# A change to a kernel

A Trainium2 kernel in raw Bass. Each change is traced through the code before it is run; then its result is given, and at the end why.

## The inputs

From the reference program:

~~~python
kernel_name = 'mk_decoder_preln_d1_seqx_r8_08f2de'
~~~

The reference program's inputs, by name, type and shape:

~~~text
x: float32 [16, 128, 256]
ctx_2048: float32 [16, 128, 256]
L0_attn_wq: float32 [256, 256]
L0_attn_bq: float32 [256]
L0_attn_wk: float32 [256, 256]
L0_attn_bk: float32 [256]
L0_attn_wv: float32 [256, 256]
L0_attn_bv: float32 [256]
L0_attn_wo: float32 [256, 256]
L0_attn_bo: float32 [256]
L0_xattn_Wq: float32 [128, 128]
L0_xattn_bq: float32 [128]
L0_xattn_Wk: float32 [128, 128]
L0_xattn_bk: float32 [128]
L0_xattn_Wv: float32 [128, 128]
L0_xattn_bv: float32 [128]
L0_xattn_Wo: float32 [128, 128]
L0_xattn_bo: float32 [128]
L0_ffn_Wr: float32 [32, 256]
L0_ffn_br: float32 [32]
L0_ffn_W1: float32 [32, 128, 256]
L0_ffn_W2: float32 [32, 256, 128]
L0_ffn_Ws1: float32 [256, 256]
L0_ffn_Ws2: float32 [256, 256]
~~~

## The kernel

This version passes the check below. Parts that the changes do not touch are left out, as marked.

~~~python
from contextlib import ExitStack
import concourse.bass as bass
from concourse import mybir
F32 = mybir.dt.float32
F32R = mybir.dt.float32r
BF16 = mybir.dt.bfloat16
ALU = mybir.AluOpType
ACT = mybir.ActivationFunctionType
AX = mybir.AxisListType
P = 128
EPS = 1e-5
ROUTED_SCALE = 2.5
FIRST, LAST = 4, 16
STAGES = ("SA", "SB", "X1", "X2", "R")
SLOTS = """
p1 0, ln3a, ln1a
x2c 0, p1 1, ln3b, ln1b
x2c 1, p1 2, x3T
x2c 2, x2c 3, p1 3, xT
x2c 4, mT, logits
x2c 5, x1c 0, xpv 0, qk
x2c 6, x1c 1, gates 0
# ... lines 23 to 36 left out
SCRIPT = [s.strip() for line in SLOTS.strip().splitlines() for s in line.split(",")]
SCORES, EXPS = ("p1", "x1c"), ("p2", "x2c")
STAGE_OF = {"p1": "SB", "p2": "SB", "mT": "SB", "pv": "SB", "norm": "SB", "attnT": "SB", "wo": "SB", "ln2a": "SB",
# ... lines 40 to 42 left out
def decoder_layer(nc, x, ctx_in, wqkv, qk_bias, v_bias, wo, bo, xw, xqk_bias, xv_bias, xbo, wr, br, experts, eye,
                  out, gates_dram):
    B, T, D = x.shape
    H = 16
    HD = D // H
    XH = T // H
    E = wr.shape[2]
    NE = experts.shape[0]
    SCALE = float(D) ** -0.5
    XSCALE = float(T) ** -0.5
    NX = D // P
    assert T == P and D == 2 * P and 3 * 2 * HD == 96 and 3 * 4 * XH == 96 and NE % 2 == 0
    class Turn:
        def __init__(self, pair, parity):
            self.it = pair * 2 + parity
            self.pair = pair
            self.parity = parity
        def batch(self, stage, back=0):
            return self.it - (STAGES.index(stage) + back)
        def side(self, stage):
            return (self.parity + STAGES.index(stage)) % 2
        def earlier_on_side(self, stage):
            return self.pair + (self.parity - STAGES.index(stage)) // 2
        def has(self, stage):
            return not isinstance(self.it, int) or 0 <= self.batch(stage) < B
        def steps(self):
            for s in SCRIPT:
                name, _, n = s.partition(" ")
                if self.has(STAGE_OF[name]):
                    yield name, int(n or 0)
    def turns(eng):
        for it in range(FIRST):
            yield Turn(it // 2, it % 2)
        with eng.Fori(FIRST // 2, LAST // 2) as pair:
            yield Turn(pair, 0)
            yield Turn(pair, 1)
        for it in range(LAST, B + len(STAGES) - 1):
            yield Turn(it // 2, it % 2)
    def ring(turn, kinds, step, n):
        def each(it):
            return sum(1 for s in SCRIPT if s.split()[0] in kinds and 0 <= it - STAGES.index(STAGE_OF[s.split()[0]]) < B)
        if isinstance(turn.it, int):
            before = sum(each(it) for it in range(turn.it))
        else:
            before = (turn.it - FIRST) * each(FIRST) + sum(each(it) for it in range(FIRST))
        within = [s for s in turn.steps() if s[0] in kinds].index((step, n))
        return within % 2, before + within + 1
    with ExitStack() as stack:
        def sb(name, shape, dt=F32):
            return stack.enter_context(nc.sbuf_tensor(name, shape, dt))
        def sem(name):
            return stack.enter_context(nc.semaphore(name))
# ... lines 95 to 112 left out
        xn = [sb(f"xn{i}", [P, D]) for i in range(3)]
        exponents = sb("exponents", [P, E + 1])
        xnT = sb("xnT", [P, 2, T])
        qk_full = sb("qk_full", [P, 4, T])
        qk_hi = sb("qk_hi", [P, 4, T])
        qk_lo = sb("qk_lo", [P, 4, T])
        Q3 = [sb(f"Q3_{i}", [98, 8, 2, T]) for i in range(2)]
        K3 = [sb(f"K3_{i}", [98, 8, T]) for i in range(2)]
        V1 = [sb(f"V1_{i}", [P, H, 32]) for i in range(2)]
        negmax = sb("negmax", [P, H])
        max_hi = sb("max_hi", [H, T])
        max_lo = sb("max_lo", [H, T])
        probs = sb("probs", [P, H, T])
        pv_sb = sb("pv_sb", [P, 4, T])
        rsum = sb("rsum", [P, H])
        attn = sb("attn", [P, D])
        attnT = sb("attnT", [P, 2, T])
        x_bo = sb("x_bo", [P, D])
        xqk_full = sb("xqk_full", [P, 2, D])
        xqk_hi = sb("xqk_hi", [P, 2, D])
        xqk_lo = sb("xqk_lo", [P, 2, D])
        XQ3 = [sb(f"XQ3_{i}", [98, 4, 4, D]) for i in range(2)]
        XK3 = [sb(f"XK3_{i}", [98, 4, D]) for i in range(2)]
        XV1 = [sb(f"XV1_{i}", [P, NX, H, 32]) for i in range(2)]
        xnegmax = sb("xnegmax", [P, NX, H])
        xmax_hi = sb("xmax_hi", [H, D])
        xmax_lo = sb("xmax_lo", [H, D])
        xprobs = sb("xprobs", [P, NX, H, D])
        xpv_sb = sb("xpv_sb", [P, 4, D])
# ... lines 142 to 145 left out
        x3T = sb("x3T", [P, 2, B * T])
# ... lines 147 to 165 left out
        inv_total = sb("inv_total", [P, 1])
        gates = sb("gates", [P, E])
        root_gates = sb("root_gates", [P, E])
        gatesT = sb("gatesT", [E, T])
        w_sb = [sb(f"w_sb{i}", [P, 4, P]) for i in range(2)]
        groot = [probs[:, 8 * i:8 * i + 8, :].rearrange("p (a h) t -> p a (h t)", a=2) for i in range(2)]
        act1 = [xprobs[:, 0, 2 * i:2 * i + 2, :].rearrange("p a t -> p (a t)") for i in range(4)]
        act2 = [xprobs[:, 1, 2 * i:2 * i + 2, :].rearrange("p a t -> p (a t)") for i in range(4)]
        zeros = sb("zeros", [P, 512], BF16)
        ones = sb("ones", [64, (NE - E) * B * T // 64])
        bank = [stack.enter_context(nc.psum_tensor(f"bank{i}", [P, 512], F32)) for i in range(8)]
        score_ring, exp_ring, pv_bank, A, Bk = bank[0:2], bank[2:4], bank[4:6], bank[6], bank[7]
        loaded_w, loaded_x, loaded_ctx = sem("loaded_w"), sem("loaded_x"), [sem("loaded_ctx0"), sem("loaded_ctx1")]
        cleared, consts_set, pool_consts = sem("cleared"), sem("consts_set"), sem("pool_consts")
# ... lines 180 to 185 left out
        exps_in, exps_done = sem("exps_in"), sem("exps_done")
# ... lines 187 to 191 left out
        pv_in, pv_copied, norm_in = sem("pv_in"), sem("pv_copied"), sem("norm_in")
# ... lines 193 to 198 left out
        xpv_in = sem("xpv_in")
# ... lines 200 to 202 left out
        x3T_in, x3T_now_done, x3T_kept = sem("x3T_in"), sem("x3T_now_done"), sem("x3T_kept")
        logits_in, logits_done, neg_exp_done = sem("logits_in"), sem("logits_done"), sem("neg_exp_done")
        gate_steps = sem("gate_steps")
        root_done, gT_in, gatesT_done, gates_stored = sem("root_done"), sem("gT_in"), sem("gatesT_done"), sem("gates_stored")
        GATE_STEPS = 19
        GATE_PARTS = (0, 4, 8, 11, 14, 16)
        ones_stored = sem("ones_stored")
        passed = sem("passed")
        w_loaded = [sem("w_loaded0"), sem("w_loaded1")]
        groot_loaded = [sem("groot_loaded0"), sem("groot_loaded1")]
        hidden_in, act1_done, act2_done, expert_added = sem("hidden_in"), sem("act1_done"), sem("act2_done"), sem("expert_added")
        half_in, half_added, out_stored = sem("half_in"), sem("half_added"), sem("out_stored")
        def after(eng, s, batch, n=1, k=0, by=1):
            if isinstance(batch, int) and batch < 0:
                return
            eng.wait_ge(s, (batch * n + k + 1) * by)
        def after_alone(eng, s, batch, n=1, k=0, by=1):
            if isinstance(batch, int):
                after(eng, s, batch, n, k, by)
            else:
                after(eng, s, batch, n, k, by)
                eng.sem_inc(passed, 1)
        A_USES = [("x3T", x3T_now_done, 1, 0), ("xT", xnT_done, 1, 0), ("v", v_done, 1, 0),
                  ("norm", attn_done, 1, 0), ("wo", x1_done, 1, 0), ("xnorm0", xattn_done, 2, 0), ("gT", gatesT_done, 1, 0),
                  ("xattnT", xattnT_done, 1, 0), ("xv", xv_done, 1, 0)]
        B_USES = [("mT", max_lo_done, 1, 0), ("logits", logits_done, 1, 0), ("qk", qk_full_done, 1, 0),
# ... lines 229 to 232 left out
        def bank_free(eng, turn, uses, name):
            at = [u[0] for u in uses].index(name)
            order = [(u, 0) for u in reversed(uses[:at])] + [(u, 1) for u in reversed(uses)]
            for (use, s, n, k), back in order:
                b = turn.batch(STAGE_OF[use.rstrip("01")], back)
                if not isinstance(b, int) or 0 <= b < B:
                    after(eng, s, b, n, k)
                    return
        block = stack.enter_context(nc.Block())
        @block.sync
        def _(sp):
            for dst, src in ((xres[:, 0, :], x[0]), (eye_sb[:], eye)):
                sp.dma_start(dst, src).then_inc(loaded_x, 16)
            for dst, src in ((wqkv_sb[:], wqkv), (qkb_sb[:], qk_bias), (vb_sb[:], v_bias), (wo_sb[:], wo), (bo_sb[:], bo),
                             (xw_sb[:], xw), (xqkb_sb[:], xqk_bias), (xvb_sb[:], xv_bias), (xbo_sb[:], xbo), (wr_sb[:], wr),
                             (br_sb[:], br), (xres[:, 1:B, :], x[1:B].rearrange("b t d -> t b d"))):
                sp.dma_start(dst, src).then_inc(loaded_w, 16)
            for i in range(2):
                sp.dma_start(ctx_sb[i][:], ctx_in[i]).then_inc(loaded_ctx[i], 16)
            sp.wait_ge(consts_set, 1)
            for turn in turns(sp):
                for name, n in turn.steps():
                    b, side = turn.batch(STAGE_OF[name]), turn.side(STAGE_OF[name])
                    if name == "qk":
                        after_alone(sp, qk_hi_done, b)
                        after_alone(sp, qk_lo_done, b)
                        after_alone(sp, pv_in, b - 2)
                        for c, qs in enumerate((qk_hi, qk_hi, qk_lo)):
                            for odd in range(2):
                                r = 32 * c + 16 * odd
                                sp.dma_start(Q3[side][r:r + 16, :, odd, :], qs[:, odd, :]).then_inc(q_placed, 16)
                    elif name == "xqk":
                        after_alone(sp, xqk_hi_done, b)
                        after_alone(sp, xqk_lo_done, b)
                        after_alone(sp, xpv_in, b - 2, 4, 3)
                        for c, qs in enumerate((xqk_hi, xqk_hi, xqk_lo)):
                            for hh in range(4):
                                r = 32 * c + 8 * hh
                                sp.dma_start(XQ3[side][r:r + 8, :, hh, :],
                                             qs[32 * hh:32 * hh + 32, 0, :]).then_inc(xq_placed, 16)
                    elif name == "xv" and not (isinstance(b, int) and b + 2 >= B):
                        after_alone(sp, xv_in, b)
                        sp.dma_start(ctx_sb[side][:], ctx_in[b + 2]).then_inc(loaded_ctx[side], 16)
                    elif name == "gT":
                        after_alone(sp, gatesT_done, b)
                        sp.dma_start(gates_dram[0:E, bass.ds(b * T, T)], gatesT[:]).then_inc(gates_stored, 16)
            sp.wait_ge(gates_stored, B * 16)
            sp.wait_ge(ones_stored, 16)
            def load(j, half, it):
                for side in range(2):
                    if not (isinstance(it, int) and it == 0):
                        sp.wait_ge(expert_added, it * 4 - 2 + 2 * side)
                    sp.dma_start(w_sb[side][:], experts[j * 2 + side]).then_inc(w_loaded[side], 16)
                    row = gates_dram[bass.ds(j * 2 + side, 1), 1024 * half:1024 * half + 1024]
                    sp.dma_start(probs[:, 8 * side:8 * side + 8, :].rearrange("p h t -> p (h t)"),
                                 row.to_broadcast([P, 1024])).then_inc(groot_loaded[side], 16)
            load(0, 0, 0)
            with sp.Fori(1, NE // 2) as j:
                load(j, 0, j)
            with sp.Fori(0, NE // 2) as j:
                load(j, 1, j + NE // 2)
            for half in range(2):
                for t in range(8):
                    i = 8 * half + t
                    sp.wait_ge(half_added, i + 1)
                    sp.dma_start(out[i], xres[:, i, :]).then_inc(out_stored, 16)
            sp.wait_ge(out_stored, 16 * B)
        @block.gpsimd
        def _(pool):
            nc.gpsimd.memset(exponents[:, 0:E], 0.5)
            nc.gpsimd.memset(exponents[:, E:E + 1], -0.5)
            nc.gpsimd.memset(ones[:], 1.0).then_inc(pool_consts, 1)
            pool.wait_ge(pool_consts, 1)
            pool.dma_start(gates_dram[E:NE, :].rearrange("e (a t) -> (e a) t", a=64 // (NE - E)), ones[:]).then_inc(ones_stored, 16)
            for turn in turns(pool):
                for name, n in turn.steps():
                    b, side = turn.batch(STAGE_OF[name]), turn.side(STAGE_OF[name])
                    if name in ("ln1a", "ln2a", "ln3a"):
                        i = int(name[2]) - 1
                        after_alone(pool, mv_done[i], b)
                        nc.gpsimd.tensor_scalar(var_eps[i][:], mean_var[i][:, 1:2], EPS, None, ALU.add).then_inc(ve_done[i], 1)
                        after(pool, ve_done[i], b)
                        nc.gpsimd.tensor_tensor(rstd[i][:], var_eps[i][:], exponents[:, E:E + 1],
                                                ALU.pow).then_inc(rstd_done[i], 1)
                    elif name == "qk":
                        after(pool, qk_hi_done, b)
                        after(pool, q_placed, b - 1, 6, 5, 16)
                        after(pool, k_placed, b - 1, 6, 5, 16)
                        nc.gpsimd.tensor_tensor(qk_lo[:].bitcast(F32R), qk_full[:], qk_hi[:], ALU.subtract).then_inc(qk_lo_done, 1)
                        after_alone(pool, qk_lo_done, b)
                        after_alone(pool, pv_in, b - 2)
                        for c, ks in enumerate((qk_hi, qk_lo, qk_hi)):
                            for odd in range(2):
                                r = 32 * c + 16 * odd
                                pool.dma_start(K3[side][r:r + 16, :, :], ks[:, 2 + odd, :]).then_inc(k_placed, 16)
                    elif name == "p2" and n == 0:
                        if isinstance(b, int):
                            pool.wait_ge(loaded_w, 12 * 16)
                        after(pool, x1_done, b - 1)
                        nc.gpsimd.tensor_tensor(x_bo[:], xres[:, b, :], bo_sb[:], ALU.add).then_inc(x_bo_done, 1)
                    elif name == "xqk":
                        after(pool, xqk_hi_done, b)
                        after(pool, xq_placed, b - 1, 12, 11, 16)
                        after(pool, xk_placed, b - 1, 3, 2, 16)
                        nc.gpsimd.tensor_tensor(xqk_lo[:].bitcast(F32R), xqk_full[:], xqk_hi[:],
                                                ALU.subtract).then_inc(xqk_lo_done, 1)
                        after_alone(pool, xqk_lo_done, b)
                        after_alone(pool, xpv_in, b - 2, 4, 3)
                        for c, ks in enumerate((xqk_hi, xqk_lo, xqk_hi)):
                            pool.dma_start(XK3[side][32 * c:32 * c + 32, :, :], ks[:, 1, :]).then_inc(xk_placed, 16)
                    elif name == "x3T":
                        after(pool, x3T_now_done, b)
                        nc.gpsimd.tensor_copy(x3T[:, :, bass.ds(b * T, T)], x3T_now[:]).then_inc(x3T_kept, 1)
                    elif name == "gates" and n == 5:
                        after(pool, gate_steps, b, GATE_STEPS, GATE_STEPS - 1)
                        after(pool, gT_in, b - 1)
                        nc.gpsimd.tensor_tensor(root_gates[:], gates[:], exponents[:, 0:E], ALU.pow).then_inc(root_done, 1)
        @block.scalar
        def _(act):
            nc.scalar.preload_act_table(ACT.Exp)
            for turn in turns(act):
                for name, n in turn.steps():
                    b, side = turn.batch(STAGE_OF[name]), turn.side(STAGE_OF[name])
                    if name == "xT":
                        after(act, xT_in, b)
                        after(act, v_in, b - 1)
                        nc.scalar.copy(xnT[:], A[:, 0:2 * T].rearrange("p (c t) -> p c t", c=2)).then_inc(xnT_done, 1)
                    elif name == "qk":
                        after(act, qk_full_done, b)
                        after(act, qk_lo_done, b - 1)
                        after(act, q_placed, b - 1, 6, 5, 16)
                        after(act, k_placed, b - 1, 6, 5, 16)
                        nc.scalar.copy(qk_hi[:].bitcast(F32R), qk_full[:]).then_inc(qk_hi_done, 1)
                    elif name == "v":
                        after(act, v_in, b)
                        after(act, pv_in, b - 2)
                        act.wait_ge(consts_set, 1)
                        nc.scalar.copy(V1[side][:, :, 0:HD], A[:, 0:D].rearrange("p (h d) -> p h d", h=H)).then_inc(v_done, 1)
                    elif name == "mT":
                        after(act, mT_in, b)
                        after(act, max_placed, b - 1, 2, 1, 16)
                        nc.scalar.copy(max_hi[:].bitcast(F32R), Bk[0:H, 0:T]).then_inc(max_hi_done, 1)
                        after(act, max_hi_done, b)
                        act.dma_start(Q3[side][96:97], max_hi[:]).then_inc(max_placed, 16)
                        after(act, max_lo_done, b)
                        act.dma_start(Q3[side][97:98], max_lo[:]).then_inc(max_placed, 16)
                    elif name == "p2":
                        slot, k = ring(turn, EXPS, name, n)
# ... lines 381 to 409 left out
                    elif name == "xmT":
                        after(act, xmT_in, b)
                        after(act, xmax_placed, b - 1, 2, 1, 16)
                        nc.scalar.copy(xmax_hi[:].bitcast(F32R), Bk[0:H, 0:D]).then_inc(xmax_hi_done, 1)
                        after(act, xmax_hi_done, b)
                        act.dma_start(XQ3[side][96:97], xmax_hi[:]).then_inc(xmax_placed, 16)
                        after(act, xmax_lo_done, b)
                        act.dma_start(XQ3[side][97:98], xmax_lo[:]).then_inc(xmax_placed, 16)
                    elif name == "xattnT":
                        after(act, xattnT_in, b)
# ... lines 420 to 426 left out
                    elif name == "x3T":
                        after(act, x3T_in, b)
                        after(act, x3T_kept, b - 1)
                        after(act, logits_in, b - 1)
                        nc.scalar.copy(x3T_now[:], A[:, 0:2 * T].rearrange("p (c t) -> p c t", c=2)).then_inc(x3T_now_done, 1)
                    elif name == "logits":
                        after(act, logits_done, b)
                        nc.scalar.activation(neg_exp[:], logits[:], ACT.Exp, scale=-1.0).then_inc(neg_exp_done, 1)
                    elif name == "gT":
                        after(act, gT_in, b)
                        after(act, gates_stored, b - 1, 1, 0, 16)
                        nc.scalar.copy(gatesT[:], A[0:E, 0:T]).then_inc(gatesT_done, 1)
            def squares(it):
                for u in range(4):
                    act.wait_ge(act1_done, it * 4 + u + 1)
                    if not (isinstance(it, int) and it == 0):
                        act.wait_ge(expert_added, it * 4 + u - 3)
                    nc.scalar.activation(act2[u], act1[u], ACT.Square).then_inc(act2_done, 1)
            squares(0)
            with act.Fori(1, NE) as it:
                squares(it)
        @block.vector
        def _(dve):
            nc.vector.memset(zeros[:], 0.0)
            for i in range(2):
                nc.vector.memset(Q3[i][:], 0.0)
# ... lines 453 to 466 left out
            def norm_stats(i, b):
                after_alone(dve, st_done[i], b - 1)
                nc.vector.bn_stats(stats[i][:], xres[:, b, :]).then_inc(st_done[i], 1)
                after_alone(dve, st_done[i], b)
                nc.vector.bn_aggr(mean_var[i][:], stats[i][:]).then_inc(mv_done[i], 1)
            def norm_rows(i, b):
                after(dve, rstd_done[i], b)
                nc.vector.tensor_scalar(xn[i][:], xres[:, b, :], mean_var[i][:, 0:1], rstd[i][:], ALU.subtract,
                                        ALU.mult).then_inc(xn_done[i], 1)
            def choose_experts(b, part):
                taken = [GATE_PARTS[part]]
                def step(ins, alone=False):
                    taken[0] += 1
                    ins.then_inc(gate_steps, 1)
                    (after_alone if alone else after)(dve, gate_steps, b, GATE_STEPS, taken[0] - 1)
                if part == 0:
                    after(dve, neg_exp_done, b)
                    step(nc.vector.tensor_scalar(one_plus[:], neg_exp[:], 1.0, None, ALU.add))
                    step(nc.vector.reciprocal(sig[:], one_plus[:]))
                    sg = sig[:].rearrange("p (g a c) -> p g a c", g=8, a=2)
                    nc.vector.tensor_tensor(pair_max[:], sg[:, :, :, 0], sg[:, :, :, 1], ALU.max).then_inc(gate_steps, 1)
                    nc.vector.tensor_tensor(pair_min[:], sg[:, :, :, 0], sg[:, :, :, 1], ALU.min).then_inc(gate_steps, 1)
                    taken[0] += 2
                elif part == 1:
                    after(dve, gate_steps, b, GATE_STEPS, 3)
                    nc.vector.tensor_tensor(top1[:], pair_max[:, :, 0], pair_max[:, :, 1], ALU.max).then_inc(gate_steps, 1)
                    nc.vector.tensor_tensor(top2a[:], pair_max[:, :, 0], pair_max[:, :, 1], ALU.min).then_inc(gate_steps, 1)
                    taken[0] += 2
                    step(nc.vector.tensor_tensor(top2b[:], pair_min[:, :, 0], pair_min[:, :, 1], ALU.max))
                    nc.vector.tensor_tensor(top2[:], top2a[:], top2b[:], ALU.max).then_inc(gate_steps, 1)
                    taken[0] += 1
                elif part == 2:
                    after(dve, gate_steps, b, GATE_STEPS, 7)
                    step(nc.vector.tensor_tensor(group_w[:, 4:12], top1[:], top2[:], ALU.add), alone=True)
                    step(nc.vector.max(top_groups[:], group_w[:]), alone=True)
                    nc.vector.match_replace(groups_marked[:], top_groups[:], group_w[:], -1.0).then_inc(gate_steps, 1)
                    taken[0] += 1
                elif part == 3:
                    after(dve, gate_steps, b, GATE_STEPS, 10)
                    step(nc.vector.scalar_tensor_tensor(
                        out=masked[:, 2:2 + E].rearrange("p (g a) -> p g a", g=8),
                        in0=groups_marked[:, 4:12].unsqueeze(2).to_broadcast([P, 8, 4]), scalar=-1.0,
                        in1=sig[:].rearrange("p (g a) -> p g a", g=8), op0=ALU.is_equal, op1=ALU.mult), alone=True)
                    step(nc.vector.max(top_experts[:], masked[:]), alone=True)
                    nc.vector.match_replace(experts_marked[:], top_experts[:], masked[:], -1.0).then_inc(gate_steps, 1)
                    taken[0] += 1
                elif part == 4:
                    after(dve, gate_steps, b, GATE_STEPS, 13)
                    step(nc.vector.scalar_tensor_tensor(out=chosen[:], in0=experts_marked[:, 2:2 + E], scalar=-1.0,
                                                        in1=sig[:], op0=ALU.is_equal, op1=ALU.mult))
                    nc.vector.tensor_reduce(total[:], chosen[:], AX.X, ALU.add).then_inc(gate_steps, 1)
                    taken[0] += 1
                else:
                    after(dve, gate_steps, b, GATE_STEPS, 15)
                    step(nc.vector.tensor_scalar(total_eps[:], total[:], 1e-20, None, ALU.add))
                    step(nc.vector.reciprocal(inv_total[:], total_eps[:]))
                    after(dve, root_done, b - 1)
                    nc.vector.tensor_scalar(gates[:], chosen[:], inv_total[:], ROUTED_SCALE, ALU.mult,
                                            ALU.mult).then_inc(gate_steps, 1)
                    taken[0] += 1
                assert taken[0] == (GATE_PARTS + (GATE_STEPS,))[part + 1]
# ... lines 528 to 611 left out
                    elif name == "logits":
                        after(dve, logits_in, b)
                        after(dve, neg_exp_done, b - 1)
                        nc.vector.tensor_tensor(logits[:], Bk[:, 0:E], br_sb[:], ALU.add).then_inc(logits_done, 1)
                    elif name == "gates":
                        choose_experts(b, n)
            def gated_relus(it):
                for u in range(4):
                    side, blk = u // 2, u % 2
                    if blk == 0:
                        dve.wait_ge(groot_loaded[side], (it + 1) * 16)
                    dve.wait_ge(hidden_in, it * 4 + u + 1)
                    if not (isinstance(it, int) and it == 0):
                        dve.wait_ge(act2_done, it * 4 + u - 3)
                    nc.vector.scalar_tensor_tensor(out=act1[u], in0=bank[4 + u][:], scalar=0.0, in1=groot[side][:, blk, :],
                                                   op0=ALU.max, op1=ALU.mult).then_inc(act1_done, 1)
            def add_half(half):
                dve.wait_ge(half_in, half + 1)
                for t in range(8):
                    nc.vector.tensor_tensor(xres[:, 8 * half + t, :], bank[t // 2][:, (t % 2) * D:(t % 2 + 1) * D],
                                            xres[:, 8 * half + t, :], ALU.add).then_inc(half_added, 1)
            gated_relus(0)
            with dve.Fori(1, NE // 2) as it:
                gated_relus(it)
            add_half(0)
            with dve.Fori(NE // 2, NE) as it:
                gated_relus(it)
            add_half(1)
        @block.tensor
        def _(pe):
            def r(ap):
                return ap.bitcast(F32R)
            def ring_slot(turn, kinds, name, n, read):
                slot, k = ring(turn, kinds, name, n)
                if not isinstance(k, int) or k > 2:
                    pe.wait_ge(read, k - 2)
                return slot
# ... lines 649 to 651 left out
            for turn in turns(pe):
                for name, n in turn.steps():
# ... lines 654 to 664 left out
                    elif name == "p2":
                        if n == 0:
                            after(pe, max_placed, b, 2, 1, 16)
                        slot = ring_slot(turn, EXPS, name, n, exps_done)
                        for i in range(2):
                            g = 2 * n + i
                            mm = pe.matmul(exp_ring[slot][:, i * 2 * T:(i + 1) * 2 * T], r(K3[side][:, g, :]),
                                           r(Q3[side][:, g, :, :]), start=True, stop=True)
                        mm.then_inc(exps_in, 1)
                    elif name == "x1c":
                        if n == 0:
                            after(pe, xq_placed, b, 12, 11, 16)
                            after(pe, xk_placed, b, 3, 2, 16)
                        slot = ring_slot(turn, SCORES, name, n, scores_max)
# ... lines 679 to 682 left out
                        mm.then_inc(scores_in, 1)
                    elif name == "x2c":
                        if n == 0:
                            after(pe, xmax_placed, b, 2, 1, 16)
                        g, kt, pair = n // 4, n // 2 % 2, n % 2
                        slot = ring_slot(turn, EXPS, name, n, exps_done)
                        pe.matmul(exp_ring[slot][:], r(XK3[side][:, g, kt * P:(kt + 1) * P]),
                                  r(XQ3[side][:, g, 2 * pair:2 * pair + 2, :]), start=True, stop=True).then_inc(exps_in, 1)
                    elif name == "xT":
                        after(pe, xn_done[0], b)
                        bank_free(pe, turn, A_USES, "xT")
                        for c in range(2):
                            mm = pe.transpose(A[:, c * T:(c + 1) * T], xn[0][:, c * P:(c + 1) * P], eye_sb[:])
                        mm.then_inc(xT_in, 1)
# ... lines 697 to 791 left out
                    elif name == "y":
                        after(pe, xattnT_done, b)
                        bank_free(pe, turn, B_USES, "y")
                        pe.matmul(Bk[:, 0:D], xw_sb[:, 3, :], xattnT[:], start=True, stop=True).then_inc(y_in, 1)
                    elif name == "x3T":
                        after(pe, xn_done[2], b)
# ... lines 798 to 812 left out
            pe.wait_ge(gatesT_done, B)
            pe.wait_ge(x3T_kept, B)
            def clear_half(half):
                if half:
                    pe.wait_ge(half_added, 8 * half)
                for i in range(4):
                    pe.matmul(bank[i][:], zeros[:, 0:P], zeros[:], start=True, stop=False, skip_group_check=True)
            def expert_pair(it, half):
                def hidden(u):
                    side, blk = u // 2, u % 2
                    if blk == 0:
                        pe.wait_ge(w_loaded[side], (it + 1) * 16)
                    if not (isinstance(it, int) and it == 0):
                        pe.wait_ge(act1_done, it * 4 + u - 3)
                    at = 1024 * half + 512 * blk
                    for c in range(2):
                        mm = pe.matmul(bank[4 + u][:], w_sb[side][:, c, :], x3T[:, c, at:at + 512], start=(c == 0), stop=(c == 1))
                    mm.then_inc(hidden_in, 1)
                def output(u):
                    side, blk = u // 2, u % 2
                    pe.wait_ge(act2_done, it * 4 + u + 1)
                    for t in range(4):
                        tile = 4 * blk + t
                        mm = pe.matmul(bank[tile // 2][:, (tile % 2) * D:(tile % 2 + 1) * D], act2[u][:, t * P:(t + 1) * P],
                                       w_sb[side][:, 2:4, :], start=False, stop=False, skip_group_check=True)
                    mm.then_inc(expert_added, 1)
                hidden(0)
                hidden(1)
                output(0)
                hidden(2)
                output(1)
                hidden(3)
                output(2)
                output(3)
            def close_half():
                for i in range(4):
                    mm = pe.matmul(bank[i][:], zeros[:, 0:P], zeros[:], start=False, stop=True, skip_group_check=True)
                mm.then_inc(half_in, 1)
            clear_half(0)
            expert_pair(0, 0)
            with pe.Fori(1, NE // 2) as it:
                expert_pair(it, 0)
            close_half()
            clear_half(1)
            with pe.Fori(NE // 2, NE) as it:
                expert_pair(it, 1)
            close_half()
def kernel(**inputs):
    import numpy as np
    import concourse.bacc as bacc
    from concourse.bass_utils import run_bass_kernel_spmd
    def f(name):
        return np.asarray(inputs[name])
    rows = np.arange(P)
    order = [(2 * (rows % 8) + odd) * 16 + rows // 8 for odd in range(2)]
    wq, wk, wv = f("L0_attn_wq"), f("L0_attn_wk"), f("L0_attn_wv")
    bq, bk = f("L0_attn_bq"), f("L0_attn_bk")
    cols = [wq[:, order[0]], wq[:, order[1]], wk[:, order[0]], wk[:, order[1]], wv[:, 0:P], wv[:, P:2 * P]]
    wqkv = np.stack(cols, axis=1).reshape(2, P, 6, P).transpose(1, 0, 2, 3)
    qk_bias = np.stack([bq[order[0]], bq[order[1]], bk[order[0]], bk[order[1]]], axis=1)
    xorder = (4 * (rows % 4) + rows // 32) * 8 + rows // 4 % 8
    xw = np.stack([f("L0_xattn_Wq")[xorder].T, f("L0_xattn_Wk")[xorder].T, f("L0_xattn_Wv").T, f("L0_xattn_Wo").T], axis=1)
    xqk_bias = np.stack([f("L0_xattn_bq")[xorder], f("L0_xattn_bk")[xorder]], axis=1)
    W1 = np.concatenate([f("L0_ffn_W1"), f("L0_ffn_Ws1").reshape(2, P, 256)])
    W2 = np.concatenate([f("L0_ffn_W2"), f("L0_ffn_Ws2").reshape(256, 2, P).transpose(1, 0, 2)])
    w1 = W1.transpose(0, 2, 1).reshape(-1, 2, P, P).transpose(0, 2, 1, 3)
    w2 = W2.transpose(0, 2, 1).reshape(-1, P, 2, P)
    arrays = {
        "x": f("x"), "ctx_in": f("ctx_2048"), "wqkv": wqkv, "qk_bias": qk_bias,
        "v_bias": f("L0_attn_bv").reshape(2, P).T,
        "wo": f("L0_attn_wo").reshape(2, P, 256).transpose(1, 0, 2),
        "bo": np.broadcast_to(f("L0_attn_bo"), (P, 256)),
        "xw": xw, "xqk_bias": xqk_bias, "xv_bias": f("L0_xattn_bv")[:, None], "xbo": f("L0_xattn_bo")[:, None],
        "wr": f("L0_ffn_Wr").T.reshape(2, P, -1).transpose(1, 0, 2),
        "br": np.broadcast_to(f("L0_ffn_br"), (P, 32)),
        "experts": np.concatenate([w1, w2], axis=2), "eye": np.eye(P, dtype=np.float32),
    }
    arrays = {k: np.ascontiguousarray(v) for k, v in arrays.items()}
    nc = bacc.Bacc("TRN2", target_bir_lowering=False, num_devices=1)
    args = [nc.dram_tensor(k, v.shape, mybir.dt.from_np(v.dtype), kind="ExternalInput").ap() for k, v in arrays.items()]
    out = nc.dram_tensor("out", (16, P, 256), F32, kind="ExternalOutput").ap()
    gates_dram = nc.dram_tensor("gates_dram", (34, 16 * P), F32, kind="Internal").ap()
    decoder_layer(nc, *args, out, gates_dram)
    r = run_bass_kernel_spmd(nc, [arrays], core_ids=[0])
    return r.results[0]["out"]
~~~

## The check

Each version is built for the chip and then run in the instruction-level simulator with its race detector on. The run must end, and the outputs must be finite and agree with the reference within bounds. A version can fail by a data race, a semaphore race, a deadlock, NaN or inf, wrong values, a read of memory that it has not written, or a refusal by the build. The simulator fills memory that was never written with NaN and refuses most reads of bytes that still belong to an earlier tile.

## Change 1, to the kernel above

~~~diff
--- before.py
+++ after.py
@@ -116,8 +116,8 @@
         qk_full = sb("qk_full", [P, 4, T])
         qk_hi = sb("qk_hi", [P, 4, T])
         qk_lo = sb("qk_lo", [P, 4, T])
-        Q3 = [sb(f"Q3_{i}", [98, 8, 2, T]) for i in range(2)]
-        K3 = [sb(f"K3_{i}", [98, 8, T]) for i in range(2)]
+        Q3 = [sb(f"Q3_{i}", [P, 8, 2, T]) for i in range(2)]
+        K3 = [sb(f"K3_{i}", [P, 8, T]) for i in range(2)]
         V1 = [sb(f"V1_{i}", [P, H, 32]) for i in range(2)]
         negmax = sb("negmax", [P, H])
         max_hi = sb("max_hi", [H, T])
@@ -131,8 +131,8 @@
         xqk_full = sb("xqk_full", [P, 2, D])
         xqk_hi = sb("xqk_hi", [P, 2, D])
         xqk_lo = sb("xqk_lo", [P, 2, D])
-        XQ3 = [sb(f"XQ3_{i}", [98, 4, 4, D]) for i in range(2)]
-        XK3 = [sb(f"XK3_{i}", [98, 4, D]) for i in range(2)]
+        XQ3 = [sb(f"XQ3_{i}", [P, 4, 4, D]) for i in range(2)]
+        XK3 = [sb(f"XK3_{i}", [P, 4, D]) for i in range(2)]
         XV1 = [sb(f"XV1_{i}", [P, NX, H, 32]) for i in range(2)]
         xnegmax = sb("xnegmax", [P, NX, H])
         xmax_hi = sb("xmax_hi", [H, D])
@@ -169,8 +169,11 @@
         gatesT = sb("gatesT", [E, T])
         w_sb = [sb(f"w_sb{i}", [P, 4, P]) for i in range(2)]
         groot = [probs[:, 8 * i:8 * i + 8, :].rearrange("p (a h) t -> p a (h t)", a=2) for i in range(2)]
-        act1 = [xprobs[:, 0, 2 * i:2 * i + 2, :].rearrange("p a t -> p (a t)") for i in range(4)]
-        act2 = [xprobs[:, 1, 2 * i:2 * i + 2, :].rearrange("p a t -> p (a t)") for i in range(4)]
+        act1, act2 = [[xprobs[:, k, 2 * i:2 * i + 2, :].rearrange("p a t -> p (a t)") for i in range(4)] for k in range(2)]
+        act2_hi = [K3[i // 2][:, i % 2 * 4:i % 2 * 4 + 4, :].rearrange("p a t -> p (a t)") for i in range(4)]
+        act2_lo = [XK3[i // 2][:, i % 2 * 2:i % 2 * 2 + 2, :].rearrange("p a t -> p (a t)") for i in range(4)]
+        w_hi, w_lo = [[Q3[i][:, 2 * k:2 * k + 2].rearrange("p a b t -> p (a b) t") for i in range(2)] for k in range(2)]
+        x3_hi, x3_lo = [XQ3[i][:].rearrange("p a b d -> p (a b d)").rearrange("p (c t) -> p c t", c=2) for i in range(2)]
         zeros = sb("zeros", [P, 512], BF16)
         ones = sb("ones", [64, (NE - E) * B * T // 64])
         bank = [stack.enter_context(nc.psum_tensor(f"bank{i}", [P, 512], F32)) for i in range(8)]
@@ -210,7 +213,11 @@
         passed = sem("passed")
         w_loaded = [sem("w_loaded0"), sem("w_loaded1")]
         groot_loaded = [sem("groot_loaded0"), sem("groot_loaded1")]
+        w1_hi_done, w2_hi_done = sem("w1_hi_done"), sem("w2_hi_done")
+        w1_split, w2_split = sem("w1_split"), sem("w2_split")
+        x3_hi_done, x3_split = sem("x3_hi_done"), sem("x3_split")
         hidden_in, act1_done, act2_done, expert_added = sem("hidden_in"), sem("act1_done"), sem("act2_done"), sem("expert_added")
+        act2_hi_done, act2_split = sem("act2_hi_done"), sem("act2_split")
         half_in, half_added, out_stored = sem("half_in"), sem("half_added"), sem("out_stored")
         def after(eng, s, batch, n=1, k=0, by=1):
             if isinstance(batch, int) and batch < 0:
@@ -276,13 +283,21 @@
                     elif name == "gT":
                         after_alone(sp, gatesT_done, b)
                         sp.dma_start(gates_dram[0:E, bass.ds(b * T, T)], gatesT[:]).then_inc(gates_stored, 16)
-            sp.wait_ge(gates_stored, B * 16)
-            sp.wait_ge(ones_stored, 16)
             def load(j, half, it):
                 for side in range(2):
                     if not (isinstance(it, int) and it == 0):
-                        sp.wait_ge(expert_added, it * 4 - 2 + 2 * side)
+                        sp.wait_ge(w2_split, it * 2 - 1 + side)
+                        sp.sem_inc(passed, 1)
                     sp.dma_start(w_sb[side][:], experts[j * 2 + side]).then_inc(w_loaded[side], 16)
+                for side in range(2):
+                    if isinstance(it, int) and it == 0:
+                        if side == 0:
+                            sp.wait_ge(gates_stored, B * 16)
+                            sp.wait_ge(ones_stored, 16)
+                            sp.wait_ge(pv_in, B)
+                    else:
+                        sp.wait_ge(act1_done, it * 4 - 2 + 2 * side)
+                        sp.sem_inc(passed, 1)
                     row = gates_dram[bass.ds(j * 2 + side, 1), 1024 * half:1024 * half + 1024]
                     sp.dma_start(probs[:, 8 * side:8 * side + 8, :].rearrange("p h t -> p (h t)"),
                                  row.to_broadcast([P, 1024])).then_inc(groot_loaded[side], 16)
@@ -347,6 +362,25 @@
                         after(pool, gate_steps, b, GATE_STEPS, GATE_STEPS - 1)
                         after(pool, gT_in, b - 1)
                         nc.gpsimd.tensor_tensor(root_gates[:], gates[:], exponents[:, 0:E], ALU.pow).then_inc(root_done, 1)
+            pool.wait_ge(pv_in, B)
+            def split(it):
+                for side in range(2):
+                    first = isinstance(it, int) and it == 0
+                    e = 2 * it + side
+                    for w, (hi_done, split_done) in enumerate(((w1_hi_done, w1_split), (w2_hi_done, w2_split))):
+                        at = slice(2 * w, 2 * w + 2)
+                        if w == 0:
+                            pool.wait_ge(w_loaded[side], (it + 1) * 16)
+                        if not first:
+                            pool.wait_ge((hidden_in, expert_added)[w], 4 * it - 2 + 2 * side)
+                            pool.sem_inc(passed, 1)
+                        nc.gpsimd.tensor_copy(w_hi[side][:, at].bitcast(F32R), w_sb[side][:, at]).then_inc(hi_done, 1)
+                        pool.wait_ge(hi_done, e + 1)
+                        nc.gpsimd.tensor_tensor(w_lo[side][:, at].bitcast(F32R), w_sb[side][:, at], w_hi[side][:, at],
+                                                ALU.subtract).then_inc(split_done, 1)
+            split(0)
+            with pool.Fori(1, NE) as it:
+                split(it)
         @block.scalar
         def _(act):
             nc.scalar.preload_act_table(ACT.Exp)
@@ -436,13 +470,24 @@
                         after(act, gT_in, b)
                         after(act, gates_stored, b - 1, 1, 0, 16)
                         nc.scalar.copy(gatesT[:], A[0:E, 0:T]).then_inc(gatesT_done, 1)
+            def split_input(block):
+                if block == 0:
+                    act.wait_ge(x3T_kept, B)
+                    act.wait_ge(xpv_in, 4 * B)
+                at = slice(block * 512, block * 512 + 512)
+                nc.scalar.copy(x3_hi[:, :, at].bitcast(F32R), x3T[:, :, at]).then_inc(x3_hi_done, 1)
             def squares(it):
                 for u in range(4):
                     act.wait_ge(act1_done, it * 4 + u + 1)
                     if not (isinstance(it, int) and it == 0):
                         act.wait_ge(expert_added, it * 4 + u - 3)
+                    nc.scalar.activation(act2_hi[u].bitcast(F32R), act1[u], ACT.Square).then_inc(act2_hi_done, 1)
                     nc.scalar.activation(act2[u], act1[u], ACT.Square).then_inc(act2_done, 1)
+            for block in range(2):
+                split_input(block)
             squares(0)
+            for block in range(2, 4):
+                split_input(block)
             with act.Fori(1, NE) as it:
                 squares(it)
         @block.vector
@@ -615,27 +660,48 @@
                         nc.vector.tensor_tensor(logits[:], Bk[:, 0:E], br_sb[:], ALU.add).then_inc(logits_done, 1)
                     elif name == "gates":
                         choose_experts(b, n)
-            def gated_relus(it):
+            def split_input(block):
+                at = slice(block * 512, block * 512 + 512)
+                dve.wait_ge(x3_hi_done, block + 1)
+                nc.vector.tensor_tensor(x3_lo[:, :, at].bitcast(F32R), x3T[:, :, at], x3_hi[:, :, at], ALU.subtract)\
+                  .then_inc(x3_split, 1)
+            def gated_relu(it, u):
+                side, blk = u // 2, u % 2
+                if blk == 0:
+                    dve.wait_ge(groot_loaded[side], (it + 1) * 16)
+                dve.wait_ge(hidden_in, it * 4 + u + 1)
+                if not (isinstance(it, int) and it == 0):
+                    dve.wait_ge(act2_done, it * 4 + u - 3)
+                nc.vector.scalar_tensor_tensor(out=act1[u], in0=bank[4 + u][:], scalar=0.0, in1=groot[side][:, blk, :],
+                                               op0=ALU.max, op1=ALU.mult).then_inc(act1_done, 1)
+            def elementwise(it, more=True):
                 for u in range(4):
-                    side, blk = u // 2, u % 2
-                    if blk == 0:
-                        dve.wait_ge(groot_loaded[side], (it + 1) * 16)
-                    dve.wait_ge(hidden_in, it * 4 + u + 1)
+                    if u < 3:
+                        gated_relu(it, u + 1)
+                    elif more:
+                        gated_relu(it + 1, 0)
+                    dve.wait_ge(act2_done, it * 4 + u + 1)
                     if not (isinstance(it, int) and it == 0):
-                        dve.wait_ge(act2_done, it * 4 + u - 3)
-                    nc.vector.scalar_tensor_tensor(out=act1[u], in0=bank[4 + u][:], scalar=0.0, in1=groot[side][:, blk, :],
-                                                   op0=ALU.max, op1=ALU.mult).then_inc(act1_done, 1)
+                        dve.wait_ge(expert_added, it * 4 + u - 3)
+                    dve.wait_ge(act2_hi_done, it * 4 + u + 1)
+                    nc.vector.tensor_tensor(act2_lo[u].bitcast(F32R), act2[u], act2_hi[u], ALU.subtract).then_inc(act2_split, 1)
             def add_half(half):
                 dve.wait_ge(half_in, half + 1)
                 for t in range(8):
                     nc.vector.tensor_tensor(xres[:, 8 * half + t, :], bank[t // 2][:, (t % 2) * D:(t % 2 + 1) * D],
                                             xres[:, 8 * half + t, :], ALU.add).then_inc(half_added, 1)
-            gated_relus(0)
+            for block in range(2):
+                split_input(block)
+            gated_relu(0, 0)
+            elementwise(0)
+            for block in range(2, 4):
+                split_input(block)
             with dve.Fori(1, NE // 2) as it:
-                gated_relus(it)
+                elementwise(it)
             add_half(0)
-            with dve.Fori(NE // 2, NE) as it:
-                gated_relus(it)
+            with dve.Fori(NE // 2, NE - 1) as it:
+                elementwise(it)
+            elementwise(NE - 1, more=False)
             add_half(1)
         @block.tensor
         def _(pe):
@@ -668,8 +734,8 @@
                         slot = ring_slot(turn, EXPS, name, n, exps_done)
                         for i in range(2):
                             g = 2 * n + i
-                            mm = pe.matmul(exp_ring[slot][:, i * 2 * T:(i + 1) * 2 * T], r(K3[side][:, g, :]),
-                                           r(Q3[side][:, g, :, :]), start=True, stop=True)
+                            mm = pe.matmul(exp_ring[slot][:, i * 2 * T:(i + 1) * 2 * T], r(K3[side][0:98, g, :]),
+                                           r(Q3[side][0:98, g, :, :]), start=True, stop=True)
                         mm.then_inc(exps_in, 1)
                     elif name == "x1c":
                         if n == 0:
@@ -686,8 +752,8 @@
                             after(pe, xmax_placed, b, 2, 1, 16)
                         g, kt, pair = n // 4, n // 2 % 2, n % 2
                         slot = ring_slot(turn, EXPS, name, n, exps_done)
-                        pe.matmul(exp_ring[slot][:], r(XK3[side][:, g, kt * P:(kt + 1) * P]),
-                                  r(XQ3[side][:, g, 2 * pair:2 * pair + 2, :]), start=True, stop=True).then_inc(exps_in, 1)
+                        pe.matmul(exp_ring[slot][:], r(XK3[side][0:98, g, kt * P:(kt + 1) * P]),
+                                  r(XQ3[side][0:98, g, 2 * pair:2 * pair + 2, :]), start=True, stop=True).then_inc(exps_in, 1)
                     elif name == "xT":
                         after(pe, xn_done[0], b)
                         bank_free(pe, turn, A_USES, "xT")
@@ -817,45 +883,55 @@
                     pe.wait_ge(half_added, 8 * half)
                 for i in range(4):
                     pe.matmul(bank[i][:], zeros[:, 0:P], zeros[:], start=True, stop=False, skip_group_check=True)
-            def expert_pair(it, half):
-                def hidden(u):
-                    side, blk = u // 2, u % 2
-                    if blk == 0:
-                        pe.wait_ge(w_loaded[side], (it + 1) * 16)
-                    if not (isinstance(it, int) and it == 0):
-                        pe.wait_ge(act1_done, it * 4 + u - 3)
-                    at = 1024 * half + 512 * blk
-                    for c in range(2):
-                        mm = pe.matmul(bank[4 + u][:], w_sb[side][:, c, :], x3T[:, c, at:at + 512], start=(c == 0), stop=(c == 1))
-                    mm.then_inc(hidden_in, 1)
-                def output(u):
-                    side, blk = u // 2, u % 2
-                    pe.wait_ge(act2_done, it * 4 + u + 1)
-                    for t in range(4):
-                        tile = 4 * blk + t
-                        mm = pe.matmul(bank[tile // 2][:, (tile % 2) * D:(tile % 2 + 1) * D], act2[u][:, t * P:(t + 1) * P],
-                                       w_sb[side][:, 2:4, :], start=False, stop=False, skip_group_check=True)
-                    mm.then_inc(expert_added, 1)
-                hidden(0)
-                hidden(1)
-                output(0)
-                hidden(2)
-                output(1)
-                hidden(3)
-                output(2)
-                output(3)
+            def hidden(it, u, half):
+                side, blk = u // 2, u % 2
+                if blk == 0:
+                    pe.wait_ge(w1_split, it * 2 + side + 1)
+                if not (isinstance(it, int) and it == 0):
+                    pe.wait_ge(act1_done, it * 4 + u - 3)
+                elif side == 0:
+                    pe.wait_ge(x3_split, blk + 1)
+                at = 1024 * half + 512 * blk
+                parts = [(w, xs, c) for w, xs in ((w_hi, x3_hi), (w_hi, x3_lo), (w_lo, x3_hi)) for c in range(2)]
+                for i, (w, xs, c) in enumerate(parts):
+                    mm = pe.matmul(bank[4 + u][:], r(w[side][:, c, :]), r(xs[:, c, at:at + 512]), start=(i == 0),
+                                   stop=(i == len(parts) - 1))
+                mm.then_inc(hidden_in, 1)
+            def output(it, u):
+                side, blk = u // 2, u % 2
+                if blk == 0:
+                    pe.wait_ge(w2_split, it * 2 + side + 1)
+                pe.wait_ge(act2_split, it * 4 + u + 1)
+                for t in range(4):
+                    tile = 4 * blk + t
+                    for a, w in ((act2_hi, w_hi), (act2_hi, w_lo), (act2_lo, w_hi)):
+                        mm = pe.matmul(bank[tile // 2][:, (tile % 2) * D:(tile % 2 + 1) * D], r(a[u][:, t * P:(t + 1) * P]),
+                                       r(w[side][:, 2:4, :]), start=False, stop=False, skip_group_check=True)
+                mm.then_inc(expert_added, 1)
+            def expert_pair(it, half, next_half):
+                for u in range(4):
+                    if u < 2:
+                        hidden(it, u + 2, half)
+                    elif next_half is not None:
+                        hidden(it + 1, u - 2, next_half)
+                    output(it, u)
             def close_half():
                 for i in range(4):
                     mm = pe.matmul(bank[i][:], zeros[:, 0:P], zeros[:], start=False, stop=True, skip_group_check=True)
                 mm.then_inc(half_in, 1)
             clear_half(0)
-            expert_pair(0, 0)
-            with pe.Fori(1, NE // 2) as it:
-                expert_pair(it, 0)
+            hidden(0, 0, 0)
+            hidden(0, 1, 0)
+            expert_pair(0, 0, 0)
+            with pe.Fori(1, NE // 2 - 1) as it:
+                expert_pair(it, 0, 0)
+            pe.wait_ge(x3_split, 4)
+            expert_pair(NE // 2 - 1, 0, 1)
             close_half()
             clear_half(1)
-            with pe.Fori(NE // 2, NE) as it:
-                expert_pair(it, 1)
+            with pe.Fori(NE // 2, NE - 1) as it:
+                expert_pair(it, 1, 1)
+            expert_pair(NE - 1, 1, None)
             close_half()
 def kernel(**inputs):
     import numpy as np
~~~

### Trace

1. The diff, in order.
 - `Q3`, `K3`, `XQ3`, `XK3`: 98 partitions become `P`.
 - New views: `act2_hi` over `K3`, `act2_lo` over `XK3`, `w_hi`/`w_lo` over `Q3[:, 0:2]` and `Q3[:, 2:4]`, `x3_hi`/`x3_lo` over `XQ3[0]`/`XQ3[1]`.
 - Eight new semaphores: weight, input and act2 hi/split counters.
 - SP `load`: weight reload now waits on `w2_split`; gate rows wait on `act1_done`, and first on `pv_in`.
 - Pool: `split` writes weight hi/lo.
 - ScalarE: `split_input`, and a second Square into `act2_hi`.
 - VectorE: `x3_lo`, `act2_lo`, relus one step ahead.
 - PE: old matmuls sliced `0:98`; expert matmuls become three F32R products, with `hidden` two units ahead.

2. Do the views fit? A `Q3` row is 8·2·128 = 2048 elements; `[:, 2k:2k+2]` is 512, viewed as (4, 128), the shape of `w_sb`. A `K3` row is 1024, so two `act2_hi` of 512 fill one side. An `XK3` row is 1024, so two `act2_lo` of 512 fit. An `XQ3` row is 4096 = 2·2048, the shape of `x3T`. The allocator reserves the per-partition bytes whatever the partition count, so no space is added. The existing p2 and x2c operands keep partitions 0–97. The printed x1c gap is not relied on.

3. Is a reused buffer still in use at its first overwrite? Pool writes `Q3` after `pool.wait_ge(pv_in, B)`. The last `p2` matmuls precede the last `pv` on PE in dependency, and TensorE matmuls complete in program order, as the Trainium skill states, so both sides of `Q3` are finished. ScalarE writes `XQ3[0]` after `act.wait_ge(xpv_in, 4 * B)`; the existing wait `after(..., xpv_in, b - 2, 4, 3)` shows four increments a batch, so 4·B is the end. VectorE writes `XQ3[1]` after `x3_hi_done`, hence after the same point. `K3` and `XK3` are written only after act1, which needs `hidden_in` from PE past all its turns. Every DMA into these buffers completed before the matmul that consumed it.

4. Does the first gate row overwrite live `probs`? It waits on `gates_stored`, `ones_stored` and `pv_in` B. The weights are loaded earlier, but `w_sb` has no earlier user.

5. Weight split, side 0, trip 0: `w_loaded[0]` 16, copy hi, `w1_hi_done` 1, subtract lo, `w1_split` 1; then `w2_split` 1. Side 1 gives 2. In trip 5 side 0, hi W1 is overwritten after `hidden_in` 18, which is `hidden(4,1)`, the last reader of side 0. W2 waits `expert_added` 18, which is `output(4,1)`. Side 1 uses 20 in both. Trip 33 follows the same formula. Readers wait `w1_split` 2·it+side+1, and likewise `w2_split`.

6. May SP reload `w_sb` too early? At it = 5 side 0 it waits `w2_split` 9, which is expert e = 8, the fifth on side 0. The W2 subtract is the last Pool read of that side; on each Q7 core the work is FIFO and the increment fires after all cores finish, so the earlier W1 reads are done too.

7. Gate rows at it = 5: `act1_done` 18 for side 0 covers relus (4,0) and (4,1); 20 covers side 1. Those relus are the only readers of `groot`.

8. act1 and act2 reuse. Relu (it,u) waits `act2_done` 4it+u−3. The hi Square on the same element precedes it on ScalarE's strict FIFO queue, and VectorE has already waited `act2_hi_done` for that unit in the previous trip; for relu (it+1,0) it did so at u = 0 of the current trip. `act2` and `act2_hi` are rewritten after `expert_added` 4it+u−3, which follows `act2_split`, so neither PE nor the subtract still reads. `act2_lo` has its own `expert_added` wait with the same value.

9. Input blocks. Half 0 reads columns 0–1023, blocks 0 and 1: `hidden(0,0)` waits `x3_split` 1 and `hidden(0,1)` waits 2. `hidden(0,2)` skips the wait, yet PE has already passed both. Half 1 is first read in `expert_pair(NE // 2 - 1, 0, 1)`, after `pe.wait_ge(x3_split, 4)`. All bytes read are written.

10. Could the lookahead deadlock? In trip it PE runs hidden(it,2), output(it,0), hidden(it,3), output(it,1), hidden(it+1,0), output(it,2), hidden(it+1,1), output(it,3). VectorE before act2_lo(it,0) needs relu 1, whose hidden was issued in the previous trip. Before act2_lo(it,1) it needs hidden(it,2), issued before output(it,0). Before act2_lo(it,3) it needs relu (it+1,0), whose hidden stands before output(it,2). hidden(it+1,0) needs `w1_split` 2it+3: Pool must first finish split(it), needing `expert_added` 4it and `hidden_in` 4it, both from the previous trip, then `hidden_in` 4it+2, already issued, and the weight load, which needs `w2_split` 2it+1. SP's earlier gate wait for trip it is `act1_done` 4it. No arrow points forward.

11. Does the gate row for relu (it+1,0) arrive? SP first loads both weight sides, needing `w2_split` 2it+2, hence `expert_added` 4it, then `act1_done` 4it+2. All are reachable before output(it,2).

12. Loop ends, NE = 34: PE runs 0, 1–15, 16, 17–32, 33; VectorE 0, 1–16, 17–32, 33 with `more=False`; Pool and ScalarE 0–33. Each unit is counted once: 136 hidden, 136 outputs. At the half turn, hidden(17,0) and (17,1) use banks 4 and 5 before `close_half`, while output accumulates in 0–3, so `add_half(0)` meets no bank partner; `clear_half(1)` waits `half_added` 8.

13. PSUM flags. Hidden has six products with `start` on the first and `stop` on the last, in its own bank. Outputs add with `start=False` to the bank opened by the zero matmul. Bank u+4 is refilled after `act1_done` of its earlier unit.

14. Operand legality and accuracy. Every F32R operand of the expert matmuls is written through `.bitcast(F32R)`: w on Pool, x3 and act2 on ScalarE and VectorE. Pool already writes F32R in `qk_lo`; its F32R `tensor_copy` is new, SBUF to SBUF. The Trainium skill does not say how GpSimd rounds to this type. hi·hi + hi·lo + lo·hi drops only the lo·lo term, so a small residual is expected. The `for block in range` loops bind a local name in the engine functions; the decorators use the outer one.

15. Weighing: no printed line leaves an unordered access, unmet wait or unwritten byte. The riskiest new access is Pool overwriting `w_hi` in `Q3` while PE runs ahead, closed by `pool.wait_ge((hidden_in, expert_added)[w], 4 * it - 2 + 2 * side)`. The remaining doubt is a builder rule on the new F32R copy or Square. The forecast is a pass.

Verdict before the run: it passes the check (chance of passing: 83 in 100).

### Result

The version passed the check.

## Why change 1 passed

A near version read memory that it had not written, or went out of bounds:

~~~text
RuntimeError: Attempt to read data for sbuf tensor K3_0 (id: 43) accessed memory that's partially uninitialized
~~~

From that version to this one (the hunks that bear on the fault; 4 others are left out):

~~~diff
--- before.py
+++ after.py
@@ -733,6 +735,6 @@
                         for i in range(2):
                             g = 2 * n + i
-                            mm = pe.matmul(exp_ring[slot][:, i * 2 * T:(i + 1) * 2 * T], r(K3[side][:, g, :]),
-                                           r(Q3[side][:, g, :, :]), start=True, stop=True)
+                            mm = pe.matmul(exp_ring[slot][:, i * 2 * T:(i + 1) * 2 * T], r(K3[side][0:98, g, :]),
+                                           r(Q3[side][0:98, g, :, :]), start=True, stop=True)
                         mm.then_inc(exps_in, 1)
                     elif name == "x1c":
@@ -751,6 +753,6 @@
                         g, kt, pair = n // 4, n // 2 % 2, n % 2
                         slot = ring_slot(turn, EXPS, name, n, exps_done)
-                        pe.matmul(exp_ring[slot][:], r(XK3[side][:, g, kt * P:(kt + 1) * P]),
-                                  r(XQ3[side][:, g, 2 * pair:2 * pair + 2, :]), start=True, stop=True).then_inc(exps_in, 1)
+                        pe.matmul(exp_ring[slot][:], r(XK3[side][0:98, g, kt * P:(kt + 1) * P]),
+                                  r(XQ3[side][0:98, g, 2 * pair:2 * pair + 2, :]), start=True, stop=True).then_inc(exps_in, 1)
                     elif name == "xT":
                         after(pe, xn_done[0], b)
~~~

The easiest place to break was the widening of `K3` from 98 partitions to `P`. In the printed lines, the `K3` DMAs write `r:r + 16` with r at most 80, so rows 0 to 95. The writer of rows 96 and 97 is left out. No printed line writes rows 98 to 127 before the layer's attention. `act2_hi` fills them only later, in the expert phase.

A `p2` matmul that still takes `K3[side][:, g, :]` would contract over all 128 rows. `K3[side][0:98, g, :]` and the same slice of `Q3` keep the read to the rows the old tensor held.

The near version used the unsliced form. Its message names `K3_0` as "partially uninitialized", so the likely reader is the `p2` matmul on side 0. That such a matmul read of never-written bytes is refused comes from the check and the message. The same slice on `XK3` and `XQ3` guards the later `x2c` read, which that run did not reach.

Elsewhere, weight splits are held by `4 * it - 2 + 2 * side` and the reload by `w2_split`. `act2_hi` is rewritten only after `expert_added`.

The trace in hindsight. The forecast was right. The deciding remark is in step 2, "operands keep partitions 0–97". It is stated as a fact, and the trace never asks what a full-height read would meet. Step 9's "All bytes read are written" speaks of the split inputs and does not argue the `K3` rows. Step 15 ranks the Pool overwrite as the riskiest access, while the near run broke at the partition slice.

Recounted: `hidden_in` 18 is unit (4,1), `w2_split` 9 is the fifth split of side 0, and 34 trips give 136 units. Step 3 leans on left-out `pv` and `xpv` lines, and step 2 leaves the `x1c` operands open. The pass settles, for build and simulator, the doubt over the F32R copy and Square; a chip run is not run.

To carry over. When a tensor is made taller so that a later phase can reuse it, check that every earlier whole-height read keeps to partitions already written, matmul contraction rows included.
